# A change to a kernel

A Trainium2 kernel in raw Bass. Each change is traced through the code before it is run; then its result is given, and at the end why.

## The inputs

The reference program's inputs, by name, type and shape:

~~~text
x: float32 [32, 128, 128]
ctx_1024: float32 [32, 120, 128]
fside_BxSxS2_0: float32 [32, 128, 120]
mask_BxSxS2_ik1: int32 [32, 128, 120]
mask_1x1xSxS2_bk1: bool [1, 1, 128, 120]
g_xattn: float32 [2]
g_ffn: float32 [2]
L0_xattn_wq_k: float32 [128, 128]
L0_xattn_wq_b: float32 [128]
L0_xattn_wk_k: float32 [128, 128]
L0_xattn_wk_b: float32 [128]
L0_xattn_wv_k: float32 [128, 128]
L0_xattn_wv_b: float32 [128]
L0_xattn_wo_k: float32 [128, 128]
L0_xattn_wo_b: float32 [128]
L0_ffn_Wg: float32 [128, 8]
L0_ffn_W1: float32 [8, 128, 512]
L0_ffn_b1: float32 [8, 512]
L0_ffn_W2: float32 [8, 512, 128]
L0_ffn_b2: float32 [8, 128]
L1_xattn_w_q: float32 [128, 128]
L1_xattn_b_q: float32 [128]
L1_xattn_w_k: float32 [128, 128]
L1_xattn_b_k: float32 [128]
L1_xattn_w_v: float32 [128, 128]
L1_xattn_b_v: float32 [128]
L1_xattn_w_o: float32 [128, 128]
L1_xattn_b_o: float32 [128]
L1_ffn_Wg: float32 [8, 128]
L1_ffn_W1: float32 [8, 512, 128]
L1_ffn_b1: float32 [8, 512]
L1_ffn_Wo: float32 [128, 256]
L1_ffn_bo: float32 [128]
~~~

## The kernel

This version passes the check below. Parts that the changes do not touch are left out, as marked.

~~~python
from contextlib import ExitStack
import concourse.bass as bass
from concourse import mybir
B, S, S2, D = 32, 128, 120, 128
H = 16
DH = D // H
E = 8
HID0 = 512
HID1 = 256
TOPK = 2
TOKENS = B * S
CAP = -(-TOKENS * TOPK * 105 // (E * 100))
SLOTS = E * CAP
CB = 4
NCH = B // CB
CT = CB * S
CK = CB * S2
RING = 3
PAIRS = H // 2
HALF = 64
Q_SLOTS = (0, 1, 2, 0, 1, 0)
K_SLOTS = (0, 0, 0, 1, 1, 2)
SLOT_ROWS = 6 * DH
SHIFT_ROW = SLOT_ROWS
SPARE = HALF - SLOT_ROWS
EPS_LN = 1e-5
EPS_GATE = 1e-9
SCALE = 1.0 / float(DH) ** 0.5
NEG_ADD = -998244352.0
NEG_SET = -float(2 ** 100)
SKIP = float(2 ** 20)
ALU = mybir.AluOpType
ACT = mybir.ActivationFunctionType
# ... lines 34 to 39 left out
AX_X = mybir.AxisListType.X
class Signal:
    def __init__(self, handle):
        self.handle, self.value = handle, 0
class Line:
    def __init__(self):
        self.items = []
    def put(self, emit, after=(), sig=None, by=1):
        self.items.append((emit, tuple(after), sig, by))
        if sig is None:
            return None
        sig.value += by
        return (sig, sig.value)
    def play(self, eng):
        waited = {}
        for emit, after, sig, by in self.items:
            for mark in after:
                if mark is not None and waited.get(id(mark[0]), 0) < mark[1]:
                    eng.wait_ge(mark[0].handle, mark[1])
                    waited[id(mark[0])] = mark[1]
            ins = emit(eng) if emit is not None else None
            if sig is not None:
                ins.then_inc(sig.handle, by)
def flamingo(nc, t, out, scratch):
# ... lines 64 to 66 left out
    def sig(name):
        if name not in signals:
            signals[name] = Signal(top.enter_context(nc.semaphore(name)))
        return signals[name]
    def sb(stack, name, shape, dt=F32):
        return stack.enter_context(nc.sbuf_tensor(name, shape, dt))
    def load(name, dst, src, after=(), line=None):
        return (line or sp).put(lambda e: e.dma_start(dst, src), after, sig(name), 16)
    def fence():
        marks = [(s, s.value) for s in signals.values() if s.value]
        for line in (pe, act, dve, pool, sp):
            line.put(None, marks)
# ... lines 79 to 91 left out
    cbf = sb(top, "const_bf16", [128, 3 * 128], BF16)
    ident_b, tri_b, ones_b = cbf[:, 0:128], cbf[:, 128:256], cbf[:, 256:384]
    iota8 = sb(top, "iota8", [128, E])
    wg = sb(top, "wg", [D, 2, E])
# ... lines 96 to 104 left out
    ps = top.enter_context(nc.psum_tensor("psum", [128, 8, 512], F32))
    ps_b = ps.bitcast(BF16) if hasattr(ps, "bitcast") else None
    for name, dst, src in (("ld_w", wq, "wq"), ("ld_w", wk, "wk"), ("ld_w", wv, "wv"), ("ld_w", wo, "wo"),
                           ("ld_w", cols, "cols"), ("ld_w", ident, "ident"), ("ld_w", cbf, "cbf"),
                           ("ld_w", iota8, "iota8"), ("ld_w", wg, "wg")):
        load(name, dst[:], t[src])
    load("ld_w", bv[:], t["bv"].partition_broadcast(S))
    load("ld_w", bo[:], t["bo"].partition_broadcast(S))
    weights_in = load("ld_w", g_in[:], t["g"].partition_broadcast(S))
    x_in, ctx_in = [], []
    for c0, c1 in ((0, 1), (1, NCH)):
        for c in range(c0, c1):
            x_in.append(load(f"ld_x{c0}", x[:, c0 * CB:c1 * CB, :], t["x"][:, c0 * CB:c1 * CB, :]) if c == c0 else x_in[-1])
            ctx_in.append(load(f"ld_c{c0}", ctxT[:, c0 * CK:c1 * CK], t["ctxT"][:, c0 * CK:c1 * CK]) if c == c0 else ctx_in[-1])
    act.put(lambda e: e.activation(tg_x[:, :], g_in[:, 0:2], ACT.Tanh), [weights_in], sig("tanh"))
    tanh_done = act.put(lambda e: e.activation(tg_f[:, :], g_in[:, 2:4], ACT.Tanh), (), sig("tanh"))
    const_done = pool.put(lambda e: e.memset(half_c[:], -0.5), (), sig("const"))
    for j in (0, 2):
# ... lines 123 to 128 left out
    MISC = (6, 7)
    def misc_bank():
        k = misc["n"] % 2
        misc["n"] += 1
        return k, ps[:, MISC[k], :]
    ln = {}
    def layernorm(who, slot, c, ready):
# ... lines 136 to 138 left out
        for b in range(CB):
            agg = dve.put(lambda e, b=b: e.bn_aggr(m_v[:, b, :], st[:, b, :]), [m, ln.get(("shift", who))], sig("ln_aggr"))
        ln[("agg", who)] = agg
        yield
# ... lines 143 to 153 left out
        for op in ops:
            r = [pool.put(op, r, sig("ln_rstd"))]
        ln[("shift", who)] = r[0]
        yield
        for b in range(CB):
            norm = act.put(lambda e, b=b: e.activation(xn[:, slot, b, :], x[:, c * CB + b, :], ACT.Identity,
                                                       bias=r_s[:, 5, b:b + 1], scale=r_s[:, 4, b:b + 1]),
                           r + [ln.get(("rows_free", slot))], sig("ln_norm"))
# ... lines 162 to 164 left out
        m, bank = misc_bank()
        for b in range(CB):
            tr = pe.put(lambda e, b=b: e.transpose(bank[:, b * S:(b + 1) * S], xn[:, slot, b, :], ident[:, :]),
                        [norm, misc["free"][m], weights_in], sig("ln_T"))
        ln[("rows_free", slot)] = tr
        ln[("T", who)] = misc["free"][m] = act.put(lambda e: e.copy(xnT[:, who, :], bank), [tr, ln.get(("T_free", who))], sig("ln_T_out"))
        yield
    def finish(task):
        for _ in task:
            pass
    def attention(l, bring, after_chunk):
        mem = ExitStack()
        buf = lambda name, shape, dt=F32: sb(mem, f"{name}{l}", shape, dt)
        v_rows = buf("v_rows", [S2, 2, CB, D])
        full = buf("full", [D, 2, CT])
        parts = buf("parts", [D, 2, 3, CT], BF16)
        qop = buf("q_operand", [128, RING, PAIRS, CT], BF16)
        kop = buf("k_operand", [128, RING, PAIRS, 2, CK], BF16)
        neg = buf("neg_rows", [S, 2, CB, S2], BF16)
        negT = buf("neg_cols", [S2, 2, CB, S], BF16)
        shift = buf("shift", [S, 2, H])
        rest = buf("shift_rest", [S, 2, H])
        sparts = buf("shift_parts", [S, 2, 3, H], BF16)
        spT = buf("shift_parts_T", [3 * H, 2, S], BF16)
        expT = buf("exp_T", [S2, 2, H, S])
        vx = buf("v_spread", [S2, 2, 4 * 128])
        onesx = buf("ones_spread", [S2, 4, 32])
        rden = buf("rden", [D, S])
        oT = buf("o_T", [D, 2, S])
        if l == 0:
            m_in = buf("mask_in", [S, CB, S2], I32)
            mT_in = buf("maskT_in", [S2, CB, S], I32)
            gT = buf("group_T", [S2, 2, CB, S])
            expG = buf("exp_G", [S2, 2, H, S])
        else:
            m_in = buf("mask_in", [S, S2], U8)
            mT_in = buf("maskT_in", [S2, S], U8)
        q_dram, k_dram, s_dram = scratch["q"], scratch["k"], scratch["shift"]
        n = lambda name: name
        z = []
        for r in range(RING):
            line = (dve, pool)[r % 2]
            z.append(line.put(lambda e, r=r: e.memset(kop[:, r].rearrange("p a b c -> p (a b c)").bitcast(U32), 0), (), sig(n(f"zero{r % 2}_"))))
        ones_in = []
        for r in range(RING):
            for i in range(2):
                m = load(n("ones_row"), kop[HALF * i + SHIFT_ROW:HALF * i + SHIFT_ROW + 3, r, :, i, :],
                         t["ones"][0:3], [z[r]])
        ones_in = m
        a = pool.put(lambda e: e.memset(vx[:], 0.0), (), sig(n("spread0")))
        a = pool.put(lambda e: e.memset(onesx[:], 0.0), (), sig(n("spread0")))
        for g in range(4):
            spread = pool.put(lambda e, g=g: e.memset(onesx[:, g, 8 * g:8 * g + 8], 1.0), [a], sig(n("spread1")))
        free = {}
        q_ready, k_ready, v_ready, neg_ready, g_ready = {}, {}, {}, {}, {}
        def masks(c):
            k = c % 2
            if l == 1:
                if c == 0:
                    a = load(n("mask"), m_in[:], t["mask1"])
                    a = load(n("mask"), mT_in[:], t["mask1T"])
                    pool.put(lambda e: e.tensor_scalar(neg[:, 0, 0, :], m_in[:], NEG_SET, None, ALU.mult), [a], sig(n("neg")))
                    neg_ready[0] = pool.put(lambda e: e.tensor_scalar(negT[:, 0, 0, :], mT_in[:], NEG_SET, None, ALU.mult), (), sig(n("neg")))
                neg_ready[c] = neg_ready[0]
                return
            sl = slice(c * CB, (c + 1) * CB)
            a = load(n("mask"), m_in[:], t["mask0"][:, sl, :], [free.get("m_in")])
            a = load(n("mask"), mT_in[:], t["mask0T"][:, sl, :], [free.get("m_in")])
            for _ in range(3):
                yield
            g_ready[c] = load(n(f"group{k}_"), gT[:, k], t["groupT"][:, sl, :], [free.get(("g", k)), free.get(("g2", k))])
            pool.put(lambda e: e.tensor_scalar(neg[:, k], m_in[:], -NEG_ADD, NEG_ADD, ALU.mult, ALU.add),
                     [a, free.get(("neg", k))], sig(n("neg")))
            neg_ready[c] = free["m_in"] = pool.put(
                lambda e: e.tensor_scalar(negT[:, k], mT_in[:], -NEG_ADD, NEG_ADD, ALU.mult, ALU.add),
                [free.get(("negT", k))], sig(n("neg")))
        def split(k, width, made, dram, slots, name):
            f, p = full[:, k, 0:width], parts[:, k, :, 0:width]
            a = act.put(lambda e: e.copy(p[:, 0, :], f), [made, free.get(("parts", k))], sig(n("part0")))
            yield
            a = pool.put(lambda e: e.tensor_tensor(f, f, p[:, 0, :], ALU.subtract), [a], sig(n("left")))
            yield
            a = act.put(lambda e: e.copy(p[:, 1, :], f), [a], sig(n("part1")))
            yield
            a = pool.put(lambda e: e.tensor_tensor(p[:, 2, :], f, p[:, 1, :], ALU.subtract), [a], sig(n("left")))
            free[("full", k)] = a
            yield
            for slot in slots:
                part = Q_SLOTS[slot] if k == 0 else K_SLOTS[slot]
                w = load(n(f"{name}_out"), dram[:, slot], p[:, part, :], [a])
            free[("parts", k)] = live[("split", k)] = w
        def ring_free(c):
            yield
            while c >= RING and ("exp", (c - RING + 1) * CB - 1, 1) not in live:
                yield
        def project(c, which, src, src_ready, w, bias_col, scale, width):
            m, bank = misc_bank()
            k = which
            mm = pe.put(lambda e: e.matmul(bank[:, 0:width], w[:, l, :], src, start=True, stop=True),
                        [src_ready, misc["free"][m], weights_in], sig(n("project")))
            made = misc["free"][m] = act.put(
                lambda e: e.activation(full[:, k, 0:width], bank[:, 0:width], ACT.Identity,
                                       bias=cols[:, bias_col:bias_col + 1], scale=scale), [mm, free.get(("full", k)), cols_done], sig(n("projected")))
            return mm, made
        def prep_q(c):
            yield from bring(c)
            yield from layernorm(0, 0, c, x_ready[c])
            mm, made = project(c, 0, xnT[:, 0, :], ln[("T", 0)], wq, 2 * l, SCALE, CT)
            ln[("T_free", 0)] = mm
# ... lines 274 to 278 left out
            yield from split(0, CT, made, q_dram[c], range(3), "q")
            w = live[("split", 0)]
            yield from ring_free(c)
            r = c % RING
            for i in range(2):
                of_head = q_dram[c].rearrange("(t i) s d n -> i (s d) t n", i=2)[i]
                for s0, s1, src0 in ((0, 3, 0), (3, 5, 0), (5, 6, 0)):
                    load(n(f"q_in{r}_"), qop[HALF * i + s0 * DH:HALF * i + s1 * DH, r, :, :],
                         of_head[src0 * DH:(src0 + s1 - s0) * DH], [w, free.get(("qop", r))])
                q_ready[c] = load(n(f"q_in{r}_"), qop[HALF * i + SLOT_ROWS:HALF * (i + 1), r, :, :], t["zeros"])
        def prep_k(c):
            mm, made = project(c, 1, ctxT[:, c * CK:(c + 1) * CK], ctx_in[c], wk, 2 * l + 1, 1.0, CK)
            yield
            yield from split(1, CK, made, k_dram[c], range(6), "k")
            w = live[("split", 1)]
            yield from ring_free(c)
            r = c % RING
            for i in range(2):
                of_head = k_dram[c].rearrange("(t i) s d n -> i (s d) t n", i=2)[i]
                k_ready[c] = load(n(f"k_in{r}_"), kop[HALF * i:HALF * i + SLOT_ROWS, r, :, i, :], of_head,
                                  [w, free.get(("qop", r)), ones_in, z[r]])
        def prep_v(c):
            m, bank = misc_bank()
            for b in range(CB):
                mm = pe.put(lambda e, b=b: e.matmul(bank[0:S2, b * D:(b + 1) * D], ctxT[:, (c * CB + b) * S2:(c * CB + b + 1) * S2],
                                                    wv[:, l, :], start=True, stop=True),
                            [misc["free"][m], ctx_in[c]], sig(n("v_project")))
            v_ready[c] = misc["free"][m] = dve.put(
                lambda e: e.tensor_tensor(v_rows[:, c % 2], bank[0:S2, :].rearrange("p (b d) -> p b d", b=CB),
                                          bv[0:S2, l:l + 1, :].broadcast_to([S2, CB, D]), ALU.add),
                [mm, free.get(("v", c % 2))], sig(n("v_rows")))
        BANK_S, BANK_T, BANK_AV = 0, 1, 5
        live = {}
        def scores(i, r):
            c, b = divmod(i, CB)
            k = 0 if l == 1 else c % 2
            bb = 0 if l == 1 else b
            bank = ps[:, BANK_S, 0:4 * S2].rearrange("p (h k) -> p h k", h=4)
            pe.put(lambda e: e.matmul(bank, ident_b, neg[:, k, bb:bb + 1, :].broadcast_to([S, 4, S2]), start=True, stop=False),
                   [free.get("S"), neg_ready[c], q_ready[c], k_ready[c]])
            for u in range(2):
                pt = 2 * r + u
                mm = pe.put(lambda e, u=u, pt=pt: e.matmul(bank[:, 2 * u:2 * u + 2, :], qop[:, c % RING, pt, b * S:(b + 1) * S],
                                                           kop[:, c % RING, pt, :, b * S2:(b + 1) * S2], start=False, stop=(u == 1)),
                            (), sig(n("score")) if u == 1 else None)
            mx = free["S"] = dve.put(lambda e: e.tensor_reduce(shift[:, i % 2, 4 * r:4 * r + 4], bank, AX_X, ALU.max, negate=True),
                                     [mm, free.get(("shift", i % 2))], sig(n("row_max")))
            free[("neg", c % 2)] = mm
            if r == 3:
                live[("scored", i)] = mm
                k2 = i % 2
                sp_ = sparts[:, k2]
                order = lambda a: a.rearrange("p (t i) -> p i t", i=2)
                by_part = sp_.rearrange("p s h -> p (s h)").rearrange("p (i s t) -> p i s t", i=2, s=3)
                to = lambda j: by_part[:, :, j, :]
                a = pool.put(lambda e: e.tensor_scalar(to(0), order(shift[:, k2]), 1.0, None, ALU.mult), [mx, free.get(("sparts", k2))], sig(n("shift_part")))
                a = pool.put(lambda e: e.tensor_tensor(order(rest[:, k2]), order(shift[:, k2]), to(0), ALU.subtract), [a], sig(n("shift_part")))
                a = pool.put(lambda e: e.tensor_scalar(to(1), order(rest[:, k2]), 1.0, None, ALU.mult), [a], sig(n("shift_part")))
                a = pool.put(lambda e: e.tensor_tensor(to(2), order(rest[:, k2]), to(1), ALU.subtract), [a], sig(n("shift_part")))
                free[("shift", k2)] = live[("sparts", i)] = a
        def shift_rows(i):
            c, b = divmod(i, CB)
            k2 = i % 2
            m, bank = misc_bank()
            bank_b = bank[0:3 * H, 0:S // 2].bitcast(BF16)
            tr = free[("sparts", k2)] = pe.put(lambda e: e.transpose(bank_b, sparts[:, k2].rearrange("p s h -> p (s h)"), ident_b),
                                               [live[("sparts", i)], misc["free"][m]], sig(n("shift_T")))
            cp = misc["free"][m] = act.put(lambda e: e.copy(spT[:, k2, :], bank_b), [tr, free.get(("spT", k2))], sig(n("shift_T_out")))
            w = free[("spT", k2)] = load(n(f"shift_out{k2}_"), s_dram[i], spT[:, k2, :], [cp])
            for par in range(2):
                src = s_dram[i][par * 3 * PAIRS:(par + 1) * 3 * PAIRS, :].rearrange("(s t) q -> s t q", s=3)
                live[("shift", i)] = load(n(f"shift_in{i % 4}_"), qop[HALF * par + SHIFT_ROW:HALF * par + SHIFT_ROW + 3, c % RING, :, b * S:(b + 1) * S],
                                          src, [w, live[("scored", i)]])
        def weights(i, p):
            c, b = divmod(i, CB)
            k = 0 if l == 1 else c % 2
            bb = 0 if l == 1 else b
            for half in range(2):
                bank = ps[0:S2, BANK_T + 2 * p + half, :]
                pe.put(lambda e, bank=bank: e.matmul(bank.rearrange("p (h q) -> p h q", h=4), ident_b[0:S2, 0:S2],
                                                     negT[:, k, bb:bb + 1, :].broadcast_to([S2, 4, S]), start=True, stop=False),
                       [free.get(("T", p)), live[("shift", i)]])
                for u in range(4):
                    h = 8 * p + 4 * half + u
                    mm = pe.put(lambda e, bank=bank, u=u, h=h: e.matmul(
                        bank[:, u * S:(u + 1) * S], kop[:, c % RING, h // 2, h % 2, b * S2:(b + 1) * S2],
                        qop[:, c % RING, h // 2, b * S:(b + 1) * S], start=False, stop=(u == 3)),
                        (), sig(n("logit_T")) if half == 1 and u == 3 else None)
            free[("negT", c % 2)] = mm
            free[("qop", c % RING)] = mm
            k2 = i % 2
            src = ps[0:S2, BANK_T + 2 * p:BANK_T + 2 * p + 2, :].rearrange("p a (h q) -> p (a h) q", h=4)
            ex = free[("T", p)] = act.put(lambda e: e.activation(expT[:, k2, 8 * p:8 * p + 8, :], src, ACT.Exp),
                                          [mm, free.get(("expT", k2))], sig(n("exp")))
            live[("exp", i, p)] = ex
        def gate(i, p):
            if l == 1:
                return
            c, b = divmod(i, CB)
            k2 = i % 2
            for line, name, h0, h1 in ((dve, "gate_v", 8 * p, 8 * p + 6), (pool, "gate_p", 8 * p + 6, 8 * p + 8)):
                live[(name, i, p)] = line.put(lambda e, h0=h0, h1=h1: e.tensor_tensor(
                    expG[:, k2, h0:h1, :], expT[:, k2, h0:h1, :], gT[:, c % 2, b:b + 1, :].broadcast_to([S2, h1 - h0, S]), ALU.mult),
                    [live[("exp", i, p)], g_ready[c], free.get(("expG", k2))], sig(n(name)))
            if b == CB - 1 and p == 1:
                free[("g", c % 2)] = live[("gate_v", i, 1)]
                free[("g2", c % 2)] = live[("gate_p", i, 1)]
        def spread_v(i):
            c, b = divmod(i, CB)
            dst = vx[:, i % 2, :]
            dst = bass.AP(dst.tensor, dst.offset, [list(dst.ap[0]), [128, 4], [40, 4], [1, DH]])
            a = pool.put(lambda e: e.tensor_scalar(dst, v_rows[:, c % 2, b, :].rearrange("p (j g d) -> p j g d", j=4, g=4), 1.0, None, ALU.mult),
                         [v_ready[c], spread, free.get(("vx", i % 2))], sig(n("spread_v")))
            live[("vx", i)] = a
            free[("v", c % 2)] = a
        def out_part(i, g_lo, g_hi, den):
            k2 = i % 2
            src = expT if den or l == 1 else expG
            for g in range(g_lo, g_hi):
                for j in range(4):
                    h = 4 * j + g
                    lhs = onesx[:, g, :] if den else vx[:, k2, h * 32:(h + 1) * 32]
                    dst = ps[32 * j:32 * j + 32, BANK_AV, (S if den else 0):(2 * S if den else S)]
                    after = [live[("exp", i, 0)], live[("exp", i, 1)], live[("vx", i)], free.get("AV")]
                    if not den and l == 0:
                        after += [live[(nm, i, p)] for nm in ("gate_v", "gate_p") for p in range(2)]
                    mm = pe.put(lambda e, lhs=lhs, dst=dst, h=h, g=g: e.matmul(dst, lhs, src[:, k2, h, :],
                                                                         start=(g == 0 and not den), stop=(g == 3),
                                                                         skip_group_check=True),
                                after, sig(n("av")) if (g == 3 and j == 3) else None)
            if den:
                free[("expT", k2)] = mm
                live[("den", i)] = mm
            else:
                free[("vx", k2)] = mm
                free[("expG", k2)] = mm
        def normalise(i):
            a = dve.put(lambda e: e.reciprocal(rden[:], ps[:, BANK_AV, S:2 * S]), [live[("den", i)], free.get("rden")], sig(n("rden")))
            live[("oT", i)] = free["AV"] = free["rden"] = dve.put(
                lambda e: e.tensor_tensor(oT[:, i % 2, :], ps[:, BANK_AV, 0:S], rden[:], ALU.mult),
                [a, free.get(("oT", i % 2))], sig(n("o_T")))
        def out_project(i):
            c, b = divmod(i, CB)
            m, bank = misc_bank()
            mm = free[("oT", i % 2)] = pe.put(lambda e: e.matmul(bank[:, 0:D], oT[:, i % 2, :], wo[:, l, :], start=True, stop=True),
                                              [live[("oT", i)], misc["free"][m]], sig(n("out_project")))
            misc["free"][m] = dve.put(lambda e: e.scalar_tensor_tensor(x[:, i, :], bank[:, 0:D], tg_x[:, l:l + 1], x[:, i, :],
                                                                       ALU.mult, ALU.add),
                                      [mm, x_biased[c]], sig(n("x_new")))
            if b == CB - 1:
                x_done[c] = misc["free"][m]
        x_biased, x_done = {}, {}
        LAG_T, LAG_AV = 3, 4
        for task in (prep_k(0), prep_q(0), masks(0)):
            finish(task)
        prep_v(0)
        preps, after = [prep_k(1), prep_q(1)], []
        def step():
            for task in list(preps):
                if next(task, "end") == "end":
                    preps.remove(task)
            if after and next(after[0], "end") == "end":
                after.pop(0)
        for i in range(B + LAG_AV + 1):
            c, b = divmod(i, CB)
            if b == 0:
                for task in preps:
                    finish(task)
                preps = [prep_k(c + 2), prep_q(c + 2)] if c + 2 < NCH else []
            if b == 2 and c + 1 < NCH:
                preps.append(masks(c + 1))
            if 0 <= i - LAG_AV - 1 < B:
                normalise(i - LAG_AV - 1)
            for r in range(4):
                if i < B:
                    scores(i, r)
                if r % 2 == 0 and 0 <= i - LAG_T < B:
                    weights(i - LAG_T, r // 2)
                if r == 1 and 0 <= i - LAG_AV - 1 < B:
                    out_project(i - LAG_AV - 1)
                if r == 1 and 0 <= i - 1 < B:
                    shift_rows(i - 1)
                if r == 1 and 0 <= i - LAG_AV < B:
                    out_part(i - LAG_AV, 0, 4, False)
                if r == 1 and 0 <= i - LAG_T < B:
                    spread_v(i - LAG_T)
                    gate(i - LAG_T, 0)
                if r == 3 and 0 <= i - LAG_AV < B:
                    out_part(i - LAG_AV, 0, 4, True)
                if r == 3 and 0 <= i - LAG_T < B:
                    gate(i - LAG_T, 1)
                if r == 3 and b == 3 and c + 1 < NCH:
                    prep_v(c + 1)
                step()
            j = i - LAG_AV - 1
            if j >= 0 and j % CB == CB - 1:
                after.append(after_chunk(j // CB, x_done[j // CB]))
        for task in after:
            finish(task)
        fence()
        mem.close()
        return x_done
    rt = ExitStack()
    lg = sb(rt, "r_logits", [S, CB, E])
    mx8 = sb(rt, "r_top", [S, CB, E])
    ix8 = sb(rt, "r_index", [S, CB, E], U32)
# ... lines 485 to 498 left out
    R = {}
    def zero_slots():
        flat = scratch["xe"].rearrange("n d -> (n d)")
        for at in range(0, SLOTS * D, 128 * 1024):
            k = min(1024, (SLOTS * D - at) // 128)
            R["zero"] = load("zero_slots", flat[at:at + k * 128].rearrange("(p n) -> p n", p=128), t["zero_rows"][:, 0:k])
    def choose(l):
        m, bank = misc_bank()
        for b in range(CB):
            mm = pe.put(lambda e, b=b: e.matmul(bank[:, b * E:(b + 1) * E], xnT[:, 1, b * S:(b + 1) * S], wg[:, l, :], start=True, stop=True),
                        [ln[("T", 1)], misc["free"][m]], sig("r_mm"))
        ln[("T_free", 1)] = mm
        a = misc["free"][m] = dve.put(lambda e: e.tensor_copy(lg[:], bank[:, 0:CB * E].rearrange("p (b e) -> p b e", b=CB)), [mm, R.get("lg")], sig("r_v"))
        yield
        for b in range(CB):
            a2 = dve.put(lambda e, b=b: e.max(mx8[:, b, :], lg[:, b, :]), [a, R.get("gate")], sig("r_v"))
        R["top"] = a2
        for b in range(CB):
# ... lines 517 to 519 left out
        for j in range(TOPK):
            R["hot"] = dve.put(lambda e, j=j: e.tensor_tensor(oh[:, j], iota8[:].rearrange("p (o e) -> p o e", o=1).broadcast_to([S, CB, E]),
                                                              ixf[:, j, :].rearrange("p (b o) -> p b o", o=1).broadcast_to([S, CB, E]), ALU.is_equal),
                               [a, weights_in], sig("r_v"))
    def route(c, x_done):
# ... lines 525 to 527 left out
        V = lambda fn, after: dve.put(fn, after, sig("r_v"))
        a = V(lambda e: e.tensor_tensor(gate_e[:, 0, :], mx8[:, :, 1], mx8[:, :, 0], ALU.subtract), [R["top"]])
        ex = act.put(lambda e: e.activation(gate_e[:, 1, :], gate_e[:, 0, :], ACT.Exp), [a], sig("r_exp"))
        hot = V(lambda e: e.tensor_tensor(oh_b[:], oh[:, 0], oh[:, 1], ALU.add), [R["hot"]])
        yield
        m, bank = misc_bank()
        for b in range(CB):
            srcs = [(tri_b, oh_b[:, b, :])] + [(ones_b, oh_b[:, j, :]) for j in range(b)] + [(ones_b, run_b[:, :])]
            for s_, (lhs, rhs) in enumerate(srcs):
                mm = pe.put(lambda e, lhs=lhs, rhs=rhs, b=b, s_=s_, n_=len(srcs): e.matmul(
                    bank[:, b * E:(b + 1) * E], lhs, rhs, start=(s_ == 0), stop=(s_ == n_ - 1)),
                    [hot, run0, misc["free"][m]] + ([R["run"]] if "run" in R else []), sig("r_mm"))
        for j in range(TOPK):
            a = V(lambda e, j=j: e.tensor_tensor(prod[:, j], oh[:, j], bank[:, 0:CB * E].rearrange("p (b e) -> p b e", b=CB), ALU.mult), [mm, hot])
        misc["free"][m] = a
        yield
        a = V(lambda e: e.tensor_reduce(pos[:], prod[:], AX_X, ALU.add), [a])
        t1 = V(lambda e: e.tensor_reduce(tot_f[:], oh_b[:].rearrange("p b e -> p e b"), AX_X, ALU.add), [run0])
        g = V(lambda e: e.tensor_scalar(gate_e[:, 2, :], gate_e[:, 1, :], 1.0, None, ALU.add), [ex])
        V(lambda e: e.tensor_scalar(keep[:], pos[:], float(CAP), None, ALU.is_lt), [a])
        a = V(lambda e: e.scalar_tensor_tensor(dest[:], ixf[:], float(CAP), pos[:], ALU.mult, ALU.add), [a])
# ... lines 549 to 553 left out
        a = V(lambda e: e.tensor_scalar(tmp[:], keep[:], -SKIP, SKIP, ALU.mult, ALU.add), [a])
        R["run"] = V(lambda e: e.tensor_copy(run_b[:], run_f[:]), [t1, mm])
        g = V(lambda e: e.tensor_tensor(gate_e[:, 1, :], gate_e[:, 1, :], gate_e[:, 0, :], ALU.mult), [g])
        put = V(lambda e: e.tensor_tensor(slot_put[:, :, sl], dest[:], tmp[:], ALU.add), [a])
        a = V(lambda e: e.tensor_scalar(tmp[:], keep[:], tg_f[:, 0:1], None, ALU.mult), [put])
        for j in range(TOPK):
            R["w"] = V(lambda e, j=j: e.tensor_tensor(slot_w[:, j, sl], gate_e[:, j, :], tmp[:, j, :], ALU.mult), [a, g])
        R["gate"] = R["lg"] = R["w"]
        yield
        for b in range(CB):
            for j in range(TOPK):
                sc = pool.put(lambda e, b=b, j=j: e.indirect_dma_start(
                    scratch["xe"][:, :], bass.IndirectOffsetOnAxis(slot_put[:, j, c * CB + b:c * CB + b + 1], 0),
                    xn[:, slot, b, :], None, bounds_check=SLOTS - 1, oob_is_err=False),
                    [put, R["zero"]], sig(f"scatter{c % 2}"), 16)
            yield
        R["all"] = R.get("all", []) + [sc]
        ln[("rows_free", slot)] = sc
    x_ready = {}
    def bring_x(c):
        x_ready[c] = x_in[c]
        if c == 1:
            zero_slots()
        return
        yield
    x_done = attention(0, bring_x, route)
    mem = ExitStack()
    w1 = sb(mem, "w1_raw", [D, E, HID0])
    w1h = sb(mem, "w1_high", [D, E, HID0], F32R)
    w1l = sb(mem, "w1_low", [D, E, HID0], F32R)
    w2 = sb(mem, "w2", [128, E, HID0 // 128, D])
# ... lines 585 to 587 left out
    GW = 3 * 128
# ... lines 589 to 597 left out
    for e_ in range(E):
        if e_ in (0, 1):
            hi = 1 if e_ == 0 else E
            load(f"ld_e{e_}", w1[:, e_:hi], t["w1"][:, e_:hi])
            load(f"ld_e{e_}", w2[:, e_:hi], t["w2"][:, e_:hi])
        w_in[e_] = (sig(f"ld_e{min(e_, 1)}"), 32)
    jobs = [(e_, a, w) for e_ in range(E) for a, w in groups]
    F = {}
    H_BANKS, T_BANKS, Y_BANKS = (0, 1, 2, 3), (4, 5), (6, 7)
    def fetch(n):
        e_, a, w = jobs[n]
        base = e_ * CAP + a
        full_, part_ = divmod(w, 128)
        after = [F.get(("xe", n % 3))] + R["all"]
        if full_:
            F[("in", n)] = load(f"xe_in{n % 3}", xe[:, n % 3, 0:full_, :], scratch["xe"][base:base + full_ * 128, :].rearrange("(s p) d -> p s d", p=128), after)
        if part_:
            F[("in", n)] = load(f"xe_in{n % 3}", xe[0:part_, n % 3, full_, :], scratch["xe"][base + full_ * 128:base + w, :], after)
    def turn(n):
        e_, a, w = jobs[n]
        bank = ps[:, T_BANKS[n % 2], :]
        for s_ in range(-(-w // 128)):
            r_ = min(128, w - 128 * s_)
            mm = pe.put(lambda e, s_=s_, r_=r_: e.transpose(bank[:, s_ * 128:s_ * 128 + r_], xe[0:r_, n % 3, s_, :], ident[0:r_, 0:r_]),
                        [F[("in", n)], F.get(("Tbank", n % 2))], sig("e_T"))
        F[("xe", n % 3)] = mm
        hi = act.put(lambda e: e.copy(xeh[:, n % 2, 0:w], bank[:, 0:w]), [mm, F.get(("xeTfree", n % 2))], sig("e_T_high"))
        F[("xeT", n)] = F[("Tbank", n % 2)] = dve.put(lambda e: e.tensor_tensor(xel[:, n % 2, 0:w], bank[:, 0:w], xeh[:, n % 2, 0:w].bitcast(F32), ALU.subtract),
                                                      [hi], sig("e_T_low"))
    def split_w1(e_):
        a = dve.put(lambda e: e.tensor_copy(w1h[:, e_], w1[:, e_]), [w_in[e_]], sig("e_wh"))
        F[("w1", e_)] = dve.put(lambda e: e.tensor_tensor(w1l[:, e_], w1[:, e_], w1h[:, e_].bitcast(F32), ALU.subtract), [a], sig("e_wl"))
    def up(n):
        e_, a, w = jobs[n]
        xh0, xl0 = xeh[:, n % 2, 0:w], xel[:, n % 2, 0:w]
        for q in range(NC0):
            bank = ps[:, H_BANKS[q], 0:w]
            wc = slice(q * 128, (q + 1) * 128)
            pe.put(lambda e, wc=wc, bank=bank: e.matmul(bank, w1h[:, e_, wc], xh0, start=True, stop=False),
                   [F[("xeT", n)], F[("w1", e_)], F.get(("H", q))])
            pe.put(lambda e, wc=wc, bank=bank: e.matmul(bank, w1h[:, e_, wc], xl0, start=False, stop=False))
            mm = pe.put(lambda e, wc=wc, bank=bank: e.matmul(bank, w1l[:, e_, wc], xh0, start=False, stop=True), (), sig("e_up"))
            F[("H", q)] = F[("h", n)] = act.put(lambda e, q=q, bank=bank: e.activation(hT[:, n % 2, q, 0:w], bank, ACT.Gelu_apprx_tanh, bias=b1[:, e_, q:q + 1]),
                                  [mm, consts, F.get(("hfree", n % 2))], sig("e_gelu"))
        F[("xeTfree", n % 2)] = mm
    def down(n):
        e_, a, w = jobs[n]
        bank = ps[:, Y_BANKS[n % 2], :]
        for s_ in range(-(-w // 128)):
            r_ = min(128, w - 128 * s_)
            for q in range(NC0):
                mm = pe.put(lambda e, s_=s_, r_=r_, q=q: e.matmul(bank[0:r_, s_ * D:(s_ + 1) * D], hT[:, n % 2, q, s_ * 128:s_ * 128 + r_], w2[:, e_, q, :],
                                                                  start=(q == 0), stop=(q == NC0 - 1)),
                            [F[("h", n)], F.get(("Y", n % 2))], sig("e_down") if q == NC0 - 1 else None)
        F[("hfree", n % 2)] = mm
        base = e_ * CAP + a
# ... lines 654 to 656 left out
        if full_:
            a1 = dve.put(lambda e: e.tensor_tensor(yb[:, n % 3, 0:full_, :], y3[:, 0:full_, :], b2[:, e_:e_ + 1, :].broadcast_to([128, full_, D]), ALU.add),
                         [mm, F.get(("y", n % 3))], sig("e_y"))
        if part_:
# ... lines 661 to 668 left out
    NJ = len(jobs)
# ... lines 670 to 673 left out
    for n in range(NJ):
        if n % len(groups) == 0 and n // len(groups) + 1 < E:
            split_w1(n // len(groups) + 1)
        if n + 2 < NJ:
# ... lines 678 to 697 left out
    vbo_in = load("ld_bo1", vbo[:], t["f1_bo"].partition_broadcast(S))
    tb = dve.put(lambda e: e.tensor_scalar(vbo[:], vbo[:], tg_f[:, 1:2], None, ALU.mult), [vbo_in], sig("f_bo"))
    def bring_y(c):
        for i in range(c * CB, (c + 1) * CB):
            for j in range(TOPK):
                g_ = pool.put(lambda e, i=i, j=j: e.indirect_dma_start(got[:, i % 4, j, :], None, scratch["y"][:, :],
                                                                       bass.IndirectOffsetOnAxis(slot_get[:, j, i:i + 1], 0),
                                                                       bounds_check=SLOTS - 1, oob_is_err=True),
                              ys + [F.get(("got", i % 4)), R["w"]], sig(f"gather{i % 4}"), 16)
            F[("g", i)] = g_
# ... lines 708 to 713 left out
    def add_y(i):
        a = dve.put(lambda e: e.scalar_tensor_tensor(x[:, i, :], got[:, i % 4, 0, :], slot_w[:, 0, i:i + 1], x[:, i, :], ALU.mult, ALU.add), [F[("g", i)]], sig("combine"))
        F[("got", i % 4)] = dve.put(lambda e: e.scalar_tensor_tensor(x[:, i, :], got[:, i % 4, 1, :], slot_w[:, 1, i:i + 1], x[:, i, :], ALU.mult, ALU.add), [a], sig("combine"))
    G = {}
    def weigh(c, x_done):
        yield from layernorm(1, 1 + c % 2, c, x_done)
        hi = act.put(lambda e: e.copy(xh[:, c, :], xnT[:, 1, :]), [ln[("T", 1)]], sig("f_xh"))
        yield from choose(1)
        V = lambda fn, after: dve.put(fn, after, sig("c_v"))
# ... lines 723 to 728 left out
        ex = act.put(lambda e: e.activation(csum[:, 1, :], csum[:, 0, :], ACT.Exp), [a], sig("c_exp"))
# ... lines 730 to 747 left out
        m, bank = misc_bank()
# ... lines 749 to 767 left out
    for dst, src in ((vb[:], t["f1_b1"]), (sel[:], t["sel"]), (vo[:], t["f1_wo"])):
        vin = load("ld_f1", dst, src)
    vready = {}
    def split_weights(e_):
        k = e_ % 2
        a = load(f"ld_v{k}", raw[:, k], t["f1_w1"][:, e_], [vready.get(e_ - 2)])
        a = dve.put(lambda e: e.tensor_copy(vh[:, e_], raw[:, k]), [a], sig("f_wh"))
        vready[e_] = dve.put(lambda e: e.tensor_tensor(vl[:, e_], raw[:, k], vh[:, e_].bitcast(F32), ALU.subtract), [a], sig("f_wl"))
    A_BANKS, B_BANKS, C_BANKS = (0, 1), (2, 3), (4, 5)
    outs = []
    units = [0]
    def up1(bank, c, e_, col, after):
        w = slice(col, col + 128)
        pe.put(lambda e: e.matmul(bank, vh[:, e_, w], xh[:, c, :], start=True, stop=False), after)
        pe.put(lambda e: e.matmul(bank, vh[:, e_, w], xl[:, c, :], start=False, stop=False))
        return pe.put(lambda e: e.matmul(bank, vl[:, e_, w], xh[:, c, :], start=False, stop=True), (), sig("f_up"))
# ... lines 784 to 815 left out
    def down1(c, summed):
        m, bank = misc_bank()
        for b in range(CB):
            for hc in range(2):
                mo = pe.put(lambda e, b=b, hc=hc: e.matmul(bank[:, b * D:(b + 1) * D], acc[:, c % 2, hc, b * S:(b + 1) * S], vo[:, hc, :], start=(hc == 0), stop=(hc == 1)),
                            summed + [misc["free"][m]], sig("f_out"))
        G[("accfree", c % 2)] = mo
        xs = x[:, c * CB:(c + 1) * CB, :]
        fin = misc["free"][m] = dve.put(lambda e: e.scalar_tensor_tensor(xs, bank.rearrange("p (b d) -> p b d", b=CB), tg_f[:, 1:2], xs, ALU.mult, ALU.add),
                                        [mo, G[("x_b", c)]], sig("f_x"))
        outs.append(load("out", out[:, c * CB:(c + 1) * CB, :], xs, [fin]))
# ... lines 827 to 843 left out
def kernel(**inputs):
# ... lines 845 to 858 left out
    arrays = {
# ... lines 860 to 885 left out
        "iota8": c(np.tile(np.arange(E), (128, 1))).astype(f),
# ... lines 887 to 892 left out
    t = {k: nc.dram_tensor(f"in_{k}", v.shape, mb.dt.from_np(v.dtype), kind="ExternalInput").ap() for k, v in arrays.items()}
    out = nc.dram_tensor("out_x", (S, B, D), F32, kind="ExternalOutput").ap()
    scratch = {
        "q": nc.dram_tensor("scratch_q", (NCH, H, 3, DH, CT), BF16, kind="Internal").ap(),
        "k": nc.dram_tensor("scratch_k", (NCH, H, 6, DH, CK), BF16, kind="Internal").ap(),
        "shift": nc.dram_tensor("scratch_shift", (B, 3 * H, S), BF16, kind="Internal").ap(),
        "xe": nc.dram_tensor("scratch_xe", (SLOTS, D), F32, kind="Internal").ap(),
        "y": nc.dram_tensor("scratch_y", (SLOTS, D), F32, kind="Internal").ap(),
# ... lines 901 to 905 left out
~~~

## The check

Each version is built for the chip and then run in the instruction-level simulator with its race detector on. The run must end, and the outputs must be finite and agree with the reference within bounds. A version can fail by a data race, a semaphore race, a deadlock, NaN or inf, wrong values, a read of memory that it has not written, or a refusal by the build. The simulator fills memory that was never written with NaN and refuses most reads of bytes that still belong to an earlier tile.

## Change 1, to the kernel above

~~~diff
--- before.py
+++ after.py
@@ -255,7 +255,7 @@
             free[("parts", k)] = live[("split", k)] = w
         def ring_free(c):
             yield
-            while c >= RING and ("exp", (c - RING + 1) * CB - 1, 1) not in live:
+            while c >= RING and ("exp", (c - RING + 1) * CB - 1, 3) not in live:
                 yield
         def project(c, which, src, src_ready, w, bias_col, scale, width):
             m, bank = misc_bank()
@@ -307,21 +307,22 @@
                 lambda e: e.tensor_tensor(v_rows[:, c % 2], bank[0:S2, :].rearrange("p (b d) -> p b d", b=CB),
                                           bv[0:S2, l:l + 1, :].broadcast_to([S2, CB, D]), ALU.add),
                 [mm, free.get(("v", c % 2))], sig(n("v_rows")))
-        BANK_S, BANK_T, BANK_AV = 0, 1, 5
+        S_BANKS, T_BANKS, BANK_AV = (0, 1), (2, 3, 4), 5
         live = {}
         def scores(i, r):
             c, b = divmod(i, CB)
             k = 0 if l == 1 else c % 2
             bb = 0 if l == 1 else b
-            bank = ps[:, BANK_S, 0:4 * S2].rearrange("p (h k) -> p h k", h=4)
+            sb_ = r % 2
+            bank = ps[:, S_BANKS[sb_], 0:4 * S2].rearrange("p (h k) -> p h k", h=4)
             pe.put(lambda e: e.matmul(bank, ident_b, neg[:, k, bb:bb + 1, :].broadcast_to([S, 4, S2]), start=True, stop=False),
-                   [free.get("S"), neg_ready[c], q_ready[c], k_ready[c]])
+                   [free.get(("S", sb_)), neg_ready[c], q_ready[c], k_ready[c]])
             for u in range(2):
                 pt = 2 * r + u
                 mm = pe.put(lambda e, u=u, pt=pt: e.matmul(bank[:, 2 * u:2 * u + 2, :], qop[:, c % RING, pt, b * S:(b + 1) * S],
                                                            kop[:, c % RING, pt, :, b * S2:(b + 1) * S2], start=False, stop=(u == 1)),
                             (), sig(n("score")) if u == 1 else None)
-            mx = free["S"] = dve.put(lambda e: e.tensor_reduce(shift[:, i % 2, 4 * r:4 * r + 4], bank, AX_X, ALU.max, negate=True),
+            mx = free[("S", sb_)] = dve.put(lambda e: e.tensor_reduce(shift[:, i % 2, 4 * r:4 * r + 4], bank, AX_X, ALU.max, negate=True),
                                      [mm, free.get(("shift", i % 2))], sig(n("row_max")))
             free[("neg", c % 2)] = mm
             if r == 3:
@@ -349,28 +350,27 @@
                 src = s_dram[i][par * 3 * PAIRS:(par + 1) * 3 * PAIRS, :].rearrange("(s t) q -> s t q", s=3)
                 live[("shift", i)] = load(n(f"shift_in{i % 4}_"), qop[HALF * par + SHIFT_ROW:HALF * par + SHIFT_ROW + 3, c % RING, :, b * S:(b + 1) * S],
                                           src, [w, live[("scored", i)]])
-        def weights(i, p):
+        def weights(i, r):
             c, b = divmod(i, CB)
             k = 0 if l == 1 else c % 2
             bb = 0 if l == 1 else b
-            for half in range(2):
-                bank = ps[0:S2, BANK_T + 2 * p + half, :]
-                pe.put(lambda e, bank=bank: e.matmul(bank.rearrange("p (h q) -> p h q", h=4), ident_b[0:S2, 0:S2],
-                                                     negT[:, k, bb:bb + 1, :].broadcast_to([S2, 4, S]), start=True, stop=False),
-                       [free.get(("T", p)), live[("shift", i)]])
-                for u in range(4):
-                    h = 8 * p + 4 * half + u
-                    mm = pe.put(lambda e, bank=bank, u=u, h=h: e.matmul(
-                        bank[:, u * S:(u + 1) * S], kop[:, c % RING, h // 2, h % 2, b * S2:(b + 1) * S2],
-                        qop[:, c % RING, h // 2, b * S:(b + 1) * S], start=False, stop=(u == 3)),
-                        (), sig(n("logit_T")) if half == 1 and u == 3 else None)
+            tb = (4 * i + r) % 3
+            bank = ps[0:S2, T_BANKS[tb], :]
+            pe.put(lambda e: e.matmul(bank.rearrange("p (h q) -> p h q", h=4), ident_b[0:S2, 0:S2],
+                                      negT[:, k, bb:bb + 1, :].broadcast_to([S2, 4, S]), start=True, stop=False),
+                   [free.get(("T", tb)), live[("shift", i)]])
+            for u in range(4):
+                h = 4 * r + u
+                mm = pe.put(lambda e, u=u, h=h: e.matmul(
+                    bank[:, u * S:(u + 1) * S], kop[:, c % RING, h // 2, h % 2, b * S2:(b + 1) * S2],
+                    qop[:, c % RING, h // 2, b * S:(b + 1) * S], start=False, stop=(u == 3)),
+                    (), sig(n("logit_T")) if u == 3 else None)
             free[("negT", c % 2)] = mm
             free[("qop", c % RING)] = mm
             k2 = i % 2
-            src = ps[0:S2, BANK_T + 2 * p:BANK_T + 2 * p + 2, :].rearrange("p a (h q) -> p (a h) q", h=4)
-            ex = free[("T", p)] = act.put(lambda e: e.activation(expT[:, k2, 8 * p:8 * p + 8, :], src, ACT.Exp),
-                                          [mm, free.get(("expT", k2))], sig(n("exp")))
-            live[("exp", i, p)] = ex
+            live[("exp", i, r)] = free[("T", tb)] = act.put(
+                lambda e: e.activation(expT[:, k2, 4 * r:4 * r + 4, :], bank.rearrange("p (h q) -> p h q", h=4), ACT.Exp),
+                [mm, free.get(("expT", k2))], sig(n("exp")))
         def gate(i, p):
             if l == 1:
                 return
@@ -379,7 +379,7 @@
             for line, name, h0, h1 in ((dve, "gate_v", 8 * p, 8 * p + 6), (pool, "gate_p", 8 * p + 6, 8 * p + 8)):
                 live[(name, i, p)] = line.put(lambda e, h0=h0, h1=h1: e.tensor_tensor(
                     expG[:, k2, h0:h1, :], expT[:, k2, h0:h1, :], gT[:, c % 2, b:b + 1, :].broadcast_to([S2, h1 - h0, S]), ALU.mult),
-                    [live[("exp", i, p)], g_ready[c], free.get(("expG", k2))], sig(n(name)))
+                    [live[("exp", i, 2 * p + 1)], g_ready[c], free.get(("expG", k2))], sig(n(name)))
             if b == CB - 1 and p == 1:
                 free[("g", c % 2)] = live[("gate_v", i, 1)]
                 free[("g2", c % 2)] = live[("gate_p", i, 1)]
@@ -399,7 +399,7 @@
                     h = 4 * j + g
                     lhs = onesx[:, g, :] if den else vx[:, k2, h * 32:(h + 1) * 32]
                     dst = ps[32 * j:32 * j + 32, BANK_AV, (S if den else 0):(2 * S if den else S)]
-                    after = [live[("exp", i, 0)], live[("exp", i, 1)], live[("vx", i)], free.get("AV")]
+                    after = [live[("exp", i, 3)], live[("vx", i)], free.get("AV")]
                     if not den and l == 0:
                         after += [live[(nm, i, p)] for nm in ("gate_v", "gate_p") for p in range(2)]
                     mm = pe.put(lambda e, lhs=lhs, dst=dst, h=h, g=g: e.matmul(dst, lhs, src[:, k2, h, :],
@@ -452,21 +452,21 @@
             for r in range(4):
                 if i < B:
                     scores(i, r)
-                if r % 2 == 0 and 0 <= i - LAG_T < B:
-                    weights(i - LAG_T, r // 2)
+                if 0 <= i - LAG_T < B:
+                    weights(i - LAG_T, r)
                 if r == 1 and 0 <= i - LAG_AV - 1 < B:
                     out_project(i - LAG_AV - 1)
-                if r == 1 and 0 <= i - 1 < B:
+                if r == 2 and 0 <= i - 1 < B:
                     shift_rows(i - 1)
-                if r == 1 and 0 <= i - LAG_AV < B:
-                    out_part(i - LAG_AV, 0, 4, False)
                 if r == 1 and 0 <= i - LAG_T < B:
                     spread_v(i - LAG_T)
                     gate(i - LAG_T, 0)
+                if r == 0 and 0 <= i - LAG_AV < B:
+                    gate(i - LAG_AV, 1)
+                if r == 2 and 0 <= i - LAG_AV < B:
+                    out_part(i - LAG_AV, 0, 4, False)
                 if r == 3 and 0 <= i - LAG_AV < B:
                     out_part(i - LAG_AV, 0, 4, True)
-                if r == 3 and 0 <= i - LAG_T < B:
-                    gate(i - LAG_T, 1)
                 if r == 3 and b == 3 and c + 1 < NCH:
                     prep_v(c + 1)
                 step()
@@ -566,7 +566,7 @@
                     scratch["xe"][:, :], bass.IndirectOffsetOnAxis(slot_put[:, j, c * CB + b:c * CB + b + 1], 0),
                     xn[:, slot, b, :], None, bounds_check=SLOTS - 1, oob_is_err=False),
                     [put, R["zero"]], sig(f"scatter{c % 2}"), 16)
-            yield
+                yield
         R["all"] = R.get("all", []) + [sc]
         ln[("rows_free", slot)] = sc
     x_ready = {}
~~~

### Trace

**1. Hunks in order.**
- `ring_free`: the polled key becomes `("exp", ..., 3)`.
- Bank constants: scores move from bank 0 to banks 0 and 1, logits from banks 1-4 to banks 2, 3, 4; AV stays at 5, misc at 6, 7.
- `scores`: bank chosen by `r % 2`, free mark keyed `("S", sb_)`.
- `weights(i, r)`: one bank per call, `tb = (4 * i + r) % 3`, four heads, one exp of [120, 4, 128] into `expT`.
- `gate`: waits `("exp", i, 2 * p + 1)`.
- `out_part`: waits `("exp", i, 3)`.
- Main loop: `weights` at each r; `shift_rows` at r 2; `gate(.., 0)` stays at r 1; `gate(.., 1)` moves from r 3 with LAG_T to r 0 with LAG_AV; value `out_part` moves from r 1 to r 2.
- `route`: the yield moves inside the j loop.

**2. `ring_free`.** Does the new key ever appear, and before it is needed? For c=3 the key is ("exp", 3, 3), set by `weights(3, 3)` at loop i=6, r=3. `preps` for chunk 3 starts at i=4 and is finished by `finish` at i=8, so the key is present by then. The loads that follow wait `free[("qop", 0)]`, which at that point holds the logit mark of `weights(3, 3)`, the last reader of ring slot 0's chunk 0. No endless polling and no early overwrite.

**3. Score banks.** r = 0, 1, 2, 3 uses banks 0, 1, 0, 1. `scores(0,2)` opens bank 0 with `free.get(("S", 0))`, the `row_max` mark of r=0. `start=True` clears bits in that one bank only, as the Trainium skill's PSUM page describes, and the other bank is separate. Output is 480 fp32 columns, within 512. At r=3 the `mx` mark is DVE's latest `row_max` value, which covers r = 0..2 in the counting semaphore. Closed.

**4. Logit banks.** Task 0 uses tb 0, 1, 2, 0; task 1 has 4%3 = 1, 2, 0, 1; task 31 has 124%3 = 1. Each opening matmul waits `free.get(("T", tb))`, the exp that read that bank last. Inside a call the order is start matmul, then four accumulating matmuls on PE, `stop` and increment on u=3. The lambdas capture `bank`, local to the call, so there is no late binding. The exp reads one whole bank, 4 x 128 columns. The head index is 4r+u, with `expT` columns 4r..4r+4. Consistent.

**5. `expT` reuse.** `weights(i-3, r)` at loop i writes slot (i-3)%2, last used by task i-5. `free[("expT", k2)]` comes from `out_part(i-5, .., True)` at loop i-1, r=3. In layer 0 the gates of task i-5 read `expT` as well; the value matmuls wait for both gate marks and precede the den matmuls on PE, so the den mark implies them. PE completes matmuls in program order per the Trainium skill's TensorE page. Closed.

**6. `expG` and the moved gates.** At loop i, r=0, `gate(i-4, 1)` needs ("exp", i-4, 3), set at loop i-1, r=3. `gate(i-3, 0)` at r=1 needs ("exp", i-3, 1), set just before in the same r. Slot (i-3)%2 of `expG` was read by task i-5 at loop i-1, r=2, and `free[("expG", k2)]` carries that mark. The value `out_part(i-4)` at r=2 finds all four gate keys. No missing key.

**7. `gT` with the late gate.** Does the release of a `gT` slot still precede its reload? The release is in `gate`: `if b == CB - 1 and p == 1: free[("g", c % 2)] = ...`. The reload is in `masks(c)`: `load(n(f"group{k}_"), gT[:, k], ..., [free.get(("g", k)), free.get(("g2", k))])`, evaluated when that line runs, after three yields.

`masks(c + 1)` is appended at b==2. With c=1 that is i=6, for chunk 2, slot k=0. `step()` after r=0 issues the mask loads and stops at the first yield; r=1 the second; r=2 the third; after r=3 the group load is put on SP. So chunk 2's group load is traced at i=6, r=3.

Slot 0 still holds chunk 0, whose last task is 3. Formerly `gate(i - LAG_T, 1)` ran `gate(3, 1)` at i=6, r=3, just before that `step()`, and set both marks. Now `gate(i - LAG_AV, 1)` runs `gate(3, 1)` at i=7, r=0. At i=6 neither `free[("g", 0)]` nor `free[("g2", 0)]` exists, so both `free.get` return None and the load carries no wait on any gate.

**8. Does something else order the two?** SP issues in order, and its earlier items wait for marks such as the spT copy of task 5 (`shift_rows(5)` at i=6, r=2) and ring loads. None depends on `gate_v(3,1)` or `gate_p(3,1)`, which are put on DVE and Pool only later, at i=7. In the other direction, `gate(3, 1)` waits ("exp", 3, 3), `g_ready[0]` and the `expG` mark; `g_ready[0]` is group0_ at 16, reached long ago, whereas the new load brings group0_ to 32. The `row_max` of `scores(7, 0)` ahead of it on DVE depends on chunk 1's operands, not chunk 2's group. So the DMA write of `gT[:, 0]` and the reads of `gT[:, 0, 3]` by both gates have no order either way. Even `gate(3, 0)` at r=1 of i=6 has no mark handed to the load.

Later trips: c=2, i=10, load for chunk 3 into slot 1, last reader `gate(7, 1)` at i=11; marks again None. At c=3, i=14, slot 0's mark is from task 3, not task 11: stale. The fault recurs for each chunk from 2 on, in layer 0.

**9. Other masks buffers.** `neg` for chunk c+1 waits `free[("neg", k)]`, set by chunk c-1's scores, all traced. `negT` waits `free[("negT", k)]`; at i=6 `weights(3, 3)` runs before `step()`, so the mark is current. Only `gT` lost its order.

**10. Remaining places.** `shift_rows(i-1)` at r=2 finds `live[("sparts", i-1)]` from the previous loop, and its loads are traced two loops before `weights` reads them. `spread_v` at r=1 waits the `vx` mark from loop i-1, r=2. `prep_v(c+1)` at b==3, r=3 follows chunk c-1's last `spread_v` at b==2. The AV bank: `normalise` precedes the next value matmuls, which wait `free["AV"]`. The extra `route` yields spread the scatters; the `after` list is played one task at a time and finished at the end. Parts of `layernorm`, `route` and `prep_q` are left out and are not judged.

**11. Weighing.** Banks, exp marks and gate keys hold. The moved second gate reads `gT` after the reload of its slot has been traced without a wait, on every schedule unordered. Should the load land first, the gates of task 3 would also use chunk 2's groups and give wrong values, but the unordered DMA write and engine read is the fault met first by a race detector. The forecast is a data race on `gT`, in layer 0 around i=6 to 7.

Verdict before the run: it fails with a data race (chance of passing: 4 in 100).

### Result

The version failed with a data race.

~~~text
RaceCondition: Single-core race (core 0)
WRITE(group_T0) without proper synchronization with prior op READ(group_T0) which is DVE instruction #87, but this WRITE is only synchronized with DVE instructions through #79. The current op is SDMA packets on HWDGE queue of SP (qSPDynamicHW) engines 0,1,2,3,4,5,6,7,8,9,10,11,12,13,14 (#133 on engine 0).
Prior Instruction I-10516 : DVE TensorTensor wait:S[exp]>=16 out=[dt.float32@exp_G0_set+3072:[[4096, 120], [1, 768]]] in=[dt.float32@exp_T0_set+3072:[[4096, 120], [1, 768]], dt.float32@group_T0_set+384:[[1024, 120], [0, 6], [1, 128]]] op=AluOpType.mult  update:S[gate_v]++1
Current Instruction I-16837 :  SP DMACopy out=[dt.float32@group_T0_set:[[1024, 120], [1, 512]]] in=[dt.float32@in_groupT_set+1024:[[4096, 120], [1, 512]]] queue=qSPDynamicHW mode=Copy oob_is_err=True cce_op=AluOpType.bypass single_packet=False ant_dge_precooked=True  update:S[group0_]+=16
~~~

## Trying a fix

Steps 7 and 8 found this. `group_T0+384` is `gT[:, 0, 3]`; `exp_T0+3072` with 768 elements is `gate_v(3, 1)`, and `S[exp]>=16` its fourth exp. `in_groupT_set+1024` is chunk 2's load. It must be traced after that gate; a fourth yield in `masks` suffices.

~~~diff
--- before.py
+++ after.py
@@ -231,5 +231,5 @@
             a = load(n("mask"), m_in[:], t["mask0"][:, sl, :], [free.get("m_in")])
             a = load(n("mask"), mT_in[:], t["mask0T"][:, sl, :], [free.get("m_in")])
-            for _ in range(3):
+            for _ in range(4):
                 yield
             g_ready[c] = load(n(f"group{k}_"), gT[:, k], t["groupT"][:, sl, :], [free.get(("g", k)), free.get(("g2", k))])
~~~

The load for chunk 2 now comes in `step()` at i=7, r=0, after `gate(3, 1)` in the same r has set both marks; later chunks shift alike. The `neg` and `negT` writes also move there, still before `scores(8, 0)`, and the groups are first read at i=11. Every wait names an earlier traced item, so no cycle appears. A second race hidden in left-out lines, near the extra `route` yields, is the remaining risk. Chance of passing: 88 in 100.

The patched version passed the check.

The pass confirms that the fourth yield orders the `gT` reload behind both gates, for every later chunk too, with the moved gates and new banks kept. It cures the fault: the load now carries both marks. The `neg` and `negT` writes come one `step()` later, in program order only; whether that costs overlap was not measured. The other hunks were not tested alone, and the patched version was not run on a chip. No other printed place needs mending.

## Why change 1 failed

The deciding rule comes from the code: a release mark is looked up when the line is put, and `put` keeps what `free.get` returned then, None included. Before the change, `gate(i - LAG_T, 1)` ran at i=6, r=3, just before the `step()` that put the load, so both marks were there.

On a chip the Trainium skill's overview calls unsynchronised access by parallel units a real hazard; nothing orders the DMA after the DVE and Pool reads, so task 3 could use chunk 2's groups (not run).

The trace in hindsight. Steps 7 and 8 hold and decided it: one counted the yields against the moved gate, the other looked for another order and found none. The result names only the `gate_v` read of slot 0; the `gate_p` read and the recurrences at i=10 and i=14 follow from the same lines, and the pass of the patched version agrees. The wrong values in step 11 would be a consequence of the race, not a second fault. Step 10 left the omitted parts of `layernorm`, `route` and `prep_q` unjudged; no second fault showed in the patched version.

To carry over. When a consumer is moved later in a loop that hands out release marks at trace time, count the yields of the task that reloads its buffer and check that the moved consumer has set its mark before the reload looks it up; a mark left by an earlier use of the slot does not serve.
